# A change to a kernel

A Trainium2 kernel in Tile for eight cores. Each change is traced through the code before it is run; then its result is given, and at the end why.

## The inputs

From the reference program:

~~~python
kernel_name = 'mk_macaron_d1_jaxref_r4_ecf8da'
~~~

The reference program's inputs, by name, type and shape, before any split over the cores:

~~~text
L0_attn_x: bfloat16 [2, 1024, 512]
L0_attn_w_q: bfloat16 [512, 512]
L0_attn_w_k: bfloat16 [512, 512]
L0_attn_w_v: bfloat16 [512, 512]
L0_attn_w_o: bfloat16 [512, 512]
L0_ffn_weight: bfloat16 [512, 512]
L0_ffn_bias: bfloat16 [512]
L0_ffn_ln_gamma: bfloat16 [512]
L0_ffn_ln_beta: bfloat16 [512]
~~~

## The kernel

This version passes the check below. Parts that the changes do not touch are left out, as marked.

~~~python
import numpy as np
import ml_dtypes
import concourse.bass as bass
import concourse.tile as tile
from concourse import mybir
from concourse.libnrt import ArmIdentity
from concourse.kernels.custom_comms.operand import get_peer_info
BF = mybir.dt.bfloat16
F32 = mybir.dt.float32
I16 = mybir.dt.int16
I32 = mybir.dt.int32
AF = mybir.ActivationFunctionType
AL = mybir.AluOpType
AX = mybir.AxisListType
ET = mybir.EngineType
SHIFT = 35.0
L_LO = 1e-25
L_HI = 1e33
SCALE = float(1.0 / np.sqrt(32.0))
def input_shard_spec():
    heads = (("core_b", "hbm"), None)
    return {
        "L0_attn_x": ("core_a", None, None),
        "L0_attn_w_q": heads,
        "L0_attn_w_k": heads,
        "L0_attn_w_v": heads,
    }
def _constants():
    ident = np.eye(128, dtype=np.float32)
    rot = np.zeros((128, 128), np.float32)
    for p in range(128):
# ... lines 32 to 39 left out
    cos = np.tile(np.cos(emb).T, (4, 1))
    sin = np.tile(np.sin(emb).T, (4, 1))
# ... lines 42 to 46 left out
_BY = {}
for _k in range(128):
    _a = ArmIdentity(_k, n=128)
    _BY[_a.logical] = _a
def _peer(arm, r):
    dst = _BY[arm.logical - arm.logical % 8 + r].pa
    return get_peer_info(arm.pa, dst)
def kernel(tc, ins, outs):
# ... lines 55 to 59 left out
    out_d = outs[0]
# ... lines 61 to 67 left out
    ):
        gat = [cp.tile([128, 4, 4, 128], BF, name=f"gat{t}") for t in range(2)]
        PW = [128, 64, 64]
        crecv = [cp.tile([128, 4, PW[p]], BF, name=f"crecv{p}") for p in range(3)]
        yrecv = [cp.tile([PW[p], 8, 512], BF, name=f"yrecv{p}") for p in range(3)]
        frecv = cp.tile([1, 8, 16], F32, name="frecv")
        crecv_x = cp.tile([128, 4, 256], BF, name="crecv_x")
        yrecv_x = cp.tile([128, 8, 2, 512], BF, name="yrecv_x")
        pid = nc.sync.partition_id()
# ... lines 77 to 80 left out
        ) as cc:
            g_sem, c_sem, y_sem = cc.sems[0:2], cc.sems[2:5], (cc.sems[5:7], cc.sems[7:9], cc.sems[9:11])
            f_sem, cx_sem, yx_sem = cc.sems[11], cc.sems[12], cc.sems[13:15]
            def group_send(jobs, with_flag=False):
                total, ftotal = set(), set()
                for arm in tc.SwitchCoreId([ET.Pool], n=128):
                    me = arm.logical % 8
                    g = me // 4 * 4
                    for dst_of, src_of, sem, _ in jobs:
                        inc = 0
                        for d in (1, 2, 3, 0):
                            r = g + (me % 4 + d) % 4
                            info = _peer(arm, r)
                            cc.remote_dma(
                                dst_of(me % 4), src_of(r % 4), remote_sem=sem,
                                pid=info.peer_pid, routing_id=info.peer_routing_id,
                                dma_engine_mask=info.peer_dma_mask,
                            )
                            inc += bin(info.peer_dma_mask).count("1")
                        total.add(inc)
                    if with_flag:
                        finc = 0
                        for r in range(8):
                            info = _peer(arm, r)
                            cc.remote_dma(
                                frecv[:, me, :], flag[:], remote_sem=f_sem, pid=info.peer_pid,
                                routing_id=info.peer_routing_id, dma_engine_mask=info.peer_dma_mask,
                            )
                            finc += bin(_peer(_BY[arm.logical - me + r], me).peer_dma_mask).count("1")
                        ftotal.add(finc)
                assert len(total) == 1, total
                inc = total.pop()
                for k, (_, _, sem, bufs) in enumerate(jobs):
                    cc.wait_inc(sem, inc, acquire=bufs, expected_ns=2200)
                if with_flag:
                    assert len(ftotal) == 1, ftotal
                    cc.wait_inc(f_sem, ftotal.pop(), acquire=[frecv[:]], expected_ns=2200)
            region = tc.manual_schedule(engines={ET.PE, ET.Activation, ET.DVE})
            region.__enter__()
            wf = wp.tile([128, 4, 512], BF, name="wf")
            wv_ = ins["L0_ffn_weight"].rearrange("(o p) f -> p o f", p=128)
            cst = cp.tile([128, 256], BF, name="cst")
# ... lines 123 to 126 left out
            xs = cp.tile([128, 2, 512], BF, name="xs")
# ... lines 128 to 131 left out
            gb = cp.tile([8, 128], BF, name="gb")
            nc.sync.dma_start(out=gb[0:4, :], in_=ins["L0_ffn_ln_gamma"].rearrange("(a p) -> a p", p=128))
            nc.sync.dma_start(out=gb[4:8, :], in_=ins["L0_ffn_ln_beta"].rearrange("(a p) -> a p", p=128))
            brow0 = cp.tile([1, 512], BF, name="brow0")
            nc.sync.dma_start(out=brow0[:], in_=ins["L0_ffn_bias"].rearrange("(a p) -> a p", a=1))
            wqkv = wp.tile([128, 3, 512], BF, name="wqkv")
            for i, n in enumerate(("L0_attn_w_k", "L0_attn_w_q", "L0_attn_w_v")):
                nc.sync.dma_start(out=wqkv[:, i, :], in_=ins[n][:, :])
            trig = cp.tile([128, 2, 1024], F32, name="trig")
            tv = trig_d[:, :].rearrange("p (a t) -> p a t", a=2)
            for c in range(2):
                nc.sync.dma_start(out=trig[:, :, 512 * c : 512 * c + 512], in_=tv[:, :, 512 * c : 512 * c + 512])
            wo = wp.tile([128, 4, 512], BF, name="wo")
            nc.sync.dma_start(out=wo[:], in_=ins["L0_attn_w_o"].rearrange("(o p) f -> p o f", p=128))
            ident = cst[:, 0:128]
            rot = cst[:, 128:256]
            ones_f = cp.tile([128, 128], F32, name="ones_f")
            nc.vector.memset(ones_f[:], 1.0)
            ones_b = cp.tile([128, 128], BF, name="ones_b")
            nc.vector.memset(ones_b[:], 1.0)
            warm = cp.tile([128, 512], BF, name="warm_rhs")
            nc.vector.memset(warm[:], 0.0)
            eps2 = cp.tile([128, 1], F32, name="eps2")
            nc.vector.memset(eps2[:], 1e-10)
            eps1 = cp.tile([128, 1], F32, name="eps1")
            nc.vector.memset(eps1[:], 1e-5)
            nshift = cp.tile([128, 1], F32, name="nshift")
            nc.vector.memset(nshift[:], -SHIFT)
            mrow = cp.tile([128, 2, 128], BF, name="mrow")
            nc.gpsimd.memset(mrow[:], 0.0)
            nc.gpsimd.memset(mrow[:, 0, 64:128], 1.0)
            nc.gpsimd.memset(mrow[:, 1, 0:64], -1.0e30)
            vaug = cp.tile([128, 8, 4, 33], BF, name="vaug")
            nc.gpsimd.memset(vaug[:, :, :, 32:33], 1.0)
            def ln_stats(src, scale, eps):
                n = src.shape[0]
                st = sp.tile([n, 6], F32, name="st", tag=f"st{n}")
                mv = sp.tile([n, 2], F32, name="mv", tag=f"mv{n}")
                nc.vector.bn_stats(st[:], src)
                nc.vector.bn_aggr(mv[:], st[:])
                return rstd(mv, scale, eps)
            def rstd(mv, scale, eps):
                n = mv.shape[0]
                lnv = sp.tile([n, 1], F32, name="lnv", tag=f"lnv{n}")
                rs = sp.tile([n, 1], F32, name="rs", tag=f"rs{n}")
                nc.scalar.activation(lnv[:], mv[:, 1:2], AF.Ln, bias=eps[0:n], scale=scale)
                nc.scalar.activation(rs[:], lnv[:], AF.Exp, scale=-0.5)
                return mv, rs
            def dummy(n, where=None):
                if where is None:
                    where = pp.tile([128, 512], F32, name="warm", tag="big")[:]
                for _ in range(n):
                    nc.tensor.matmul(where, ones_b[:], warm[:], start=True, stop=True)
            def normed(src, mv, rs, tag):
                n = src.shape[0]
                xn = wk.tile([n, 512], BF, name="xn", tag=f"{tag}{n}", bufs=2)
                nc.vector.tensor_scalar(
                    out=xn[:], in0=src, scalar1=mv[:, 0:1], scalar2=rs[:], op0=AL.subtract, op1=AL.mult
                )
                return xn
            def transposed(xn, tag="m"):
                n = xn.shape[0]
                ps = pp.tile([128, 4, n], BF, name="t_ps", tag=tag)
                for ft in range(4):
                    nc.tensor.transpose(ps[:, ft, :], xn[:, ft * 128 : ft * 128 + 128], ident[0:n, 0:n])
                return ps
            asum = cp.tile([128, 3], F32, name="asum")
            junk = [wk.tile([128, 1024], BF, name=f"junk{i}", tag=f"junk{i}", bufs=1) for i in range(2)]
            wt_ps = []
            def w_transposes(os_):
                for o in os_:
                    for ft in range(4):
                        nc.tensor.transpose(
                            wt_ps[ft // 2][:, ft % 2, o * 128 : o * 128 + 128],
                            wf[:, o, ft * 128 : ft * 128 + 128], ident,
                        )
            def xt_evac(xt_ps):
                xt = wk.tile([128, 4, 128], BF, name="xt", tag="xt", bufs=2)
                for ft in range(4):
                    nc.scalar.activation(
                        xt[:, ft, :], xt_ps[:, ft, :], AF.Identity, scale=gcol[:, ft : ft + 1],
                        bias=gcol[:, 4 + ft : 5 + ft],
                    )
                return xt
            def ffn1(t, xt):
                for ft in range(4):
                    nc.tensor.matmul(ys[t][:], xt[:, ft, :], wt[:, ft, :], start=False, stop=(ft == 3))
            wti = wp.tile([128, 4, 512], I16, name="wti")
            wt = wp.tile([128, 4, 512], BF, name="wt")
            wtg = wp.tile([128, 4, 512], BF, name="wtg")
            wT = wp.tile([128, 3, 4, 128], BF, name="wT")
            wR = wp.tile([128, 2, 4, 128], BF, name="wR")
            x1 = cp.tile([128, 2, 512], BF, name="x1")
            xn2t = [cp.tile([128, 4, 128], BF, name=f"xn2t{t}") for t in range(2)]
            g_job = [
                (lambda s, t=t: gat[t][:, s], lambda r, t=t: xn2t[t][:], g_sem[t], [gat[t][:]]) for t in range(2)
            ]
            def rotated(i):
                src = wT[:, i].rearrange("p f (h a k) -> p (f h) a k", a=2, k=16)
                dst = wR[:, i].rearrange("p f (h a k) -> p (f h) a k", a=2, k=16)
                nc.vector.tensor_scalar(
                    out=dst[:, :, 0, :], in0=src[:, :, 1, :], scalar1=-1.0, scalar2=None, op0=AL.mult
                )
                nc.vector.tensor_copy(dst[:, :, 1, :], src[:, :, 0, :])
            ys = [pp.tile([128, 512], F32, name="y", tag="o") for _ in range(2)]
            spare = ys[1][:]
            dummy(7, spare)
            wt_ps += [pp.tile([128, 2, 512], BF, name="wt_ps", tag="big") for _ in range(2)]
            nc.scalar.activation(
# ... lines 241 to 243 left out
            nc.vector.tensor_reduce(
                out=asum[:, 2:3], in_=wf[:, 3, :], axis=AX.X, op=AL.add, apply_absolute_value=True
            )
            w_transposes((0, 1))
            mv0, rs0 = ln_stats(xs[:, 0, :], 1.0 + 1e-5, eps2)
            tot = pp.tile([128, 4], F32, name="tot", tag="m")
            nc.tensor.matmul(tot[:, 0:3], ones_f[:], asum[:], start=True, stop=True)
            w_transposes((2, 3))
            winv = cp.tile([128, 3], F32, name="winv")
            nc.vector.tensor_reduce(out=winv[:, 2:3], in_=tot[:, 0:3], axis=AX.X, op=AL.add)
            nc.vector.tensor_scalar(
                out=winv[:, 0:1], in0=winv[:, 2:3], scalar1=float(1.0 / (512 * 512)), scalar2=1e-5,
                op0=AL.mult, op1=AL.add,
            )
            nc.vector.reciprocal(winv[:, 1:2], winv[:, 0:1])
            gb_ps = pp.tile([128, 8], BF, name="gb_ps", tag="m")
            nc.tensor.transpose(gb_ps[:], gb[:], cst[0:8, 0:8])
            nc.tensor.matmul(ys[0][:], ident, xs[:, 0, :], start=True, stop=False)
            for ft in range(2, 4):
                nc.scalar.activation(wti[:, ft, :], wt_ps[1][:, ft % 2, :], AF.Copy, scale=winv[:, 1:2])
            xn = normed(xs[:, 0, :], mv0, rs0, "xn")
            for ft in range(2):
                nc.vector.tensor_scalar(
                    out=wti[:, ft, :], in0=wt_ps[0][:, ft, :], scalar1=winv[:, 1:2], scalar2=None, op0=AL.mult,
                )
            brow = cp.tile([1, 512], BF, name="brow")
            nc.vector.tensor_scalar(out=brow[:], in0=brow0[:], scalar1=0.5, scalar2=None, op0=AL.mult)
            gcol = cp.tile([128, 8], F32, name="gcol")
            nc.vector.tensor_scalar(out=gcol[:], in0=gb_ps[:], scalar1=0.5, scalar2=None, op0=AL.mult)
            bcol = cp.tile([128, 4], BF, name="bcol")
            nc.gpsimd.tensor_copy(bcol[:], gcol[:, 4:8])
            dummy(1, spare)
            xt_ps = transposed(xn)
            dummy(4, spare)
            nc.tensor.matmul(ys[0][:], ones_b[0:1, :], brow[:], start=False, stop=False)
            for ft in range(4):
                nc.vector.tensor_scalar(
                    out=wt[:, ft, :], in0=wti[:, ft, :], scalar1=-1.0, scalar2=1.0, op0=AL.max, op1=AL.min
                )
            xt = xt_evac(xt_ps)
            w_ps = [transposed(wqkv[:, i, :], "big") for i in range(2)]
            dummy(1, spare)
            for ft in range(4):
                nc.tensor.matmul(ys[0][:], xt[:, ft, :], wt[:, ft, :], start=False, stop=(ft == 3))
            mv1, rs1 = ln_stats(xs[:, 1, :], 1.0 + 1e-5, eps2)
            nc.scalar.copy(wT[:, 0], w_ps[0][:])
            mv2, rs2 = ln_stats(ys[0][:], 1.0, eps1)
            b_ps = pp.tile([1, 512], F32, name="b_ps", tag="m")
            nc.tensor.matmul(b_ps[:], ones_b[0:1, 0:1], brow[:], start=True, stop=False)
            for ft in range(4):
                nc.tensor.matmul(b_ps[:], bcol[:, ft : ft + 1], wt[:, ft, :], start=False, stop=(ft == 3))
            xn = normed(xs[:, 1, :], mv1, rs1, "xn")
            xt_ps = transposed(xn)
            brow_f = cp.tile([33, 512], F32, name="brow_f")
            nc.scalar.copy(brow_f[0:1, :], b_ps[:])
            brow2 = cp.tile([33, 512], BF, name="brow2")
            nc.gpsimd.memset(brow2[:], 0.0)
            nc.gpsimd.tensor_copy(brow2[0:1, :], brow_f[0:1, :])
            nc.gpsimd.tensor_tensor(out=brow2[32:33, :], in0=brow_f[0:1, :], in1=brow2[0:1, :], op=AL.subtract)
            xt = xt_evac(xt_ps)
            rotated(0)
            xn2 = normed(ys[0][:], mv2, rs2, "xn2")
            dummy(2, spare)
            xt2_ps = transposed(xn2)
            nc.vector.tensor_copy(xn2t[0][:], xt2_ps[:])
            group_send(g_job[0:1])
            nc.scalar.copy(wT[:, 1], w_ps[1][:])
            nc.tensor.matmul(ys[1][:], ident, xs[:, 1, :], start=True, stop=False)
            nc.tensor.matmul(ys[1][:], ones_b[0:1, :], brow[:], start=False, stop=False)
            ffn1(1, xt)
            w_psv = transposed(wqkv[:, 2, :], "m")
            nc.scalar.copy(wT[:, 2], w_psv[:])
            rotated(1)
            mv3, rs3 = ln_stats(ys[1][:], 1.0, eps1)
            nc.scalar.copy(x1[:, 0, :], ys[0][:])
            xn2 = normed(ys[1][:], mv3, rs3, "xn2")
            woT = wp.tile([128, 4, 512], BF, name="woT")
            def prep_wo(half):
                w_ps = pp.tile([128, 2, 512], BF, name="wo_ps", tag="m")
                for o in range(4):
                    for f in range(2):
                        ft = 2 * half + f
                        nc.tensor.transpose(
                            w_ps[:, f, o * 128 : o * 128 + 128], wo[:, o, ft * 128 : ft * 128 + 128], ident
                        )
                nc.scalar.copy(woT[:, 2 * half : 2 * half + 2, :], w_ps[:])
            prep_wo(0)
            def send_tile1():
                xt2_ps = transposed(xn2)
                nc.scalar.copy(xn2t[1][:], xt2_ps[:])
                group_send(g_job[1:2])
                prep_wo(1)
                nc.scalar.copy(x1[:, 1, :], ys[1][:])
            def prep_weight():
                for ft in range(4):
                    nc.vector.tensor_scalar(
                        out=wtg[:, ft, :], in0=wt[:, ft, :], scalar1=gcol[:, ft : ft + 1], scalar2=None, op0=AL.mult
                    )
            qk = [cp.tile([128, 1024], BF, name="kT"), cp.tile([128, 1024], BF, name="qT")]
            kT, qT = qk
            pend = {}
            def proj(which, g):
                ps = pp.tile([128, 2, 256], F32, name="pj", tag="m" if g else "big")
                for a, w in enumerate((wT,) if g else (wT, wR)):
                    for ft in range(4):
                        if g < 2:
                            tok = gat[0][:, 2 * g : 2 * g + 2, ft, :]
                        else:
                            tok = gat[1][:, :, ft, 64 * (g - 2) : 64 * (g - 2) + 64]
                        nc.tensor.matmul(ps[:, a, :], w[:, which, ft, :], tok, start=(ft == 0), stop=(ft == 3))
                if g:
                    sb = wk.tile([128, 256], BF, name="pj_sb", tag="pj_sb")
                    if g == 1:
                        nc.scalar.copy(sb[:], ps[:, 0, :])
                    else:
                        nc.vector.tensor_copy(sb[:], ps[:, 0, :])
                    pend[which, g] = (ps, sb)
                else:
                    pend[which, g] = (ps, None)
            def rope(which, g):
                ps, sb = pend.pop((which, g))
                cs = slice(256 * g, 256 * g + 256)
                if sb is not None:
                    nc.tensor.matmul(ps[:, 1, :], rot, sb[:], start=True, stop=True)
                tmp = wk.tile([128, 2, 256], F32, name="tmp", tag="tmp")
                nc.vector.tensor_tensor(out=tmp[:], in0=ps[:, 0:2, :], in1=trig[:, :, cs], op=AL.mult)
                eng = nc.gpsimd if which == 0 else nc.vector
                eng.tensor_tensor(out=qk[which][:, cs], in0=tmp[:, 0, :], in1=tmp[:, 1, :], op=AL.add)
            def vproj(g, n=2):
                ps = pp.tile([128, 4, 128], F32, name="vps", tag="o" if g < 2 else "m")
                for k in range(n):
                    for ft in range(4):
                        if g < 2:
                            nc.tensor.matmul(
                                ps[:, k, :], gat[0][:, 2 * g + k, ft, :], wT[:, 2, ft, :],
                                start=(ft == 0), stop=(ft == 3),
                            )
                            continue
                        for b in range(2):
                            nc.tensor.matmul(
                                ps[64 * b : 64 * b + 64, k, :],
                                gat[1][:, 2 * k + b, ft, 64 * (g - 2) : 64 * (g - 2) + 64],
                                wT[:, 2, ft, :], start=(ft == 0), stop=(ft == 3),
                            )
                eng = nc.scalar.copy if g < 2 else nc.vector.tensor_copy
                eng(vaug[:, 2 * g : 2 * g + n, :, 0:32], ps[:, 0:n, :].rearrange("p k (h d) -> p k h d", h=4))
            PIECES = [[(0, 1), (2, 3)], [(4, 5)], [(6, 7)]]
            ctxT = [cp.tile([128, 256 * len(g)], BF, name=f"ctxT{p}") for p, g in enumerate(PIECES)]
            CHUNKS = {
# ... lines 393 to 395 left out
            UNITS = [(grp, kts, pair) for grp in CHUNKS for kts in CHUNKS[grp] for pair in range(2)]
            o_tiles = {}
            probs = {}
            def scores(i):
                grp, kts, pair = UNITS[i]
                s_ps = pp.tile([128, 2, 512], F32, name="s_ps", tag="big")
                segs = []
                col = 0
                for kt in kts:
                    qs = [q for q in grp if q >= kt]
                    n = 128 * len(qs)
                    for hh in range(2):
                        h = 2 * pair + hh
                        hp = slice(32 * h, 32 * h + 32)
                        kc = kT[hp, kt * 128 : kt * 128 + 128]
                        c0, q0 = col, qs[0] * 128
                        if kt in grp:
                            nc.tensor.matmul(
                                s_ps[:, hh, col : col + 128], mrow[hp.start : hp.start + 1, 0, :],
                                mrow[hp.start : hp.start + 1, 1, :], start=True, stop=False,
                            )
                            nc.tensor.matmul(
                                s_ps[:, hh, col : col + 128], kc, qT[hp, q0 : q0 + 128], start=False, stop=True
                            )
                            c0, q0 = c0 + 128, q0 + 128
                        if c0 < col + n:
                            nc.tensor.matmul(
                                s_ps[:, hh, c0 : col + n], kc, qT[hp, q0 : (qs[-1] + 1) * 128], start=True, stop=True
                            )
                    for q in qs:
                        segs.append((kt, q, col))
                        col += 128
                pt = pb.tile([128, 2, 512], BF, name="pt", tag="pt")
                nc.scalar.activation(pt[:, :, 0:col], s_ps[:, :, 0:col], AF.Exp, bias=nshift[:], scale=SCALE)
                probs[i] = (pt, segs)
            def open_bank(grp):
                if grp not in o_tiles:
                    bank = pp.tile([128, 512], F32, name="o_ps", tag="o")
                    o_tiles[grp] = [bank[:, 0:264].rearrange("p (a h d) -> p a h d", a=2, h=4), 0, bank]
            def weigh(i):
                grp, kts, pair = UNITS[i]
                open_bank(grp)
                o_ps = o_tiles[grp][0]
                total = 4 * sum(q + 1 for q in grp)
                pt, segs = probs.pop(i)
                for kt, q, c0 in segs:
                    for hh in range(2):
                        h = 2 * pair + hh
                        k = o_tiles[grp][1]
                        nc.tensor.matmul(
                            o_ps[:, grp.index(q), h, :], pt[:, hh, c0 : c0 + 128], vaug[:, kt, h, :],
                            start=(k == 0), stop=(k == total - 1),
                        )
                        o_tiles[grp][1] += 1
            def keep_warm(grp, n):
                open_bank(grp)
                for _ in range(n):
                    nc.tensor.matmul(
                        o_tiles[grp][2][:, 264:512], ones_b[:], warm[:, 0:248], start=o_tiles[grp][1] == 0,
                        stop=o_tiles[grp][1] == 0,
                    )
            def to_ctx(cq, dst, split=1):
                n = cq.shape[1]
                c_ps = pp.tile([128, n, 128], BF, name="c_ps", tag="m")
                for i in range(n):
                    nc.tensor.transpose(c_ps[:, i, :], cq[:, i, :], ident)
                if split == 2:
                    nc.vector.tensor_copy(dst, c_ps[:, 0, :].rearrange("p (a t) -> p a t", a=2))
                else:
                    nc.vector.tensor_copy(dst.rearrange("p (n t) -> p n t", n=n), c_ps[:])
            eq = cp.tile([128, 4, 8], BF, name="eq")
            flag = cp.tile([1, 16], F32, name="flag")
            def normalise(k):
                grp = (2 * k, 2 * k + 1)
                o_ps = o_tiles[grp][0]
                ls = o_ps[:, :, :, 32:33]
                lc = sp.tile([128, 2, 4, 1], F32, name="lc", tag="lc")
                nc.vector.tensor_scalar(out=lc[:], in0=ls, scalar1=L_HI, scalar2=L_LO, op0=AL.min, op1=AL.max)
                rl = sp.tile([128, 2, 4, 1], F32, name="rl", tag="rl")
                nc.vector.reciprocal(rl[:], lc[:])
                cq = wk.tile([128, 2, 4, 32], BF, name="cq", tag="cq")
                nc.vector.tensor_tensor(
                    out=cq[:], in0=o_ps[:, :, :, 0:32], in1=rl[:].to_broadcast([128, 2, 4, 32]), op=AL.mult
                )
                nc.vector.tensor_tensor(
                    out=eq[:, k].rearrange("p (a b c) -> p a b c", a=2, c=1), in0=lc[:], in1=ls, op=AL.is_equal
                )
                pend["n", k] = cq
            def context(k):
                cq = pend.pop(("n", k))
                p = max(k - 1, 0)
                to_ctx(
                    cq[:].rearrange("p a h d -> p a (h d)"),
                    ctxT[p][:, 256 * (k % 2) : 256 * (k % 2) + 256] if p == 0 else ctxT[p][:],
                )
            def exact():
                ctx_x = cp.tile([128, 4, 256], BF, name="ctx_x")
                for q in range(8):
                    cqs = wk.tile([128, 1, 128], BF, name="cqs", tag="cqs", bufs=2)
                    nk = 128 * (q + 1)
                    qc = slice(128 * q, 128 * q + 128)
                    for h in range(4):
                        hp = slice(32 * h, 32 * h + 32)
                        s2 = pp.tile([128, 1024], F32, name="s2", tag="big")
# ... lines 500 to 502 left out
                        mx = sp.tile([128, 3], F32, name="mx", tag="mx", bufs=2)
# ... lines 504 to 509 left out
                        dg = wk.tile([128, 128], BF, name="dg", tag="dg", bufs=2)
# ... lines 511 to 513 left out
                        st = pp.tile([128, 1024], F32, name="sT", tag="big")
# ... lines 515 to 520 left out
                        pt = pb.tile([128, 1024], BF, name="ptx", tag="pt")
                        nc.scalar.activation(pt[:, 0:nk], st[:, 0:nk], AF.Exp, scale=SCALE)
                        o2 = pp.tile([128, 33], F32, name="o2", tag="m")
# ... lines 524 to 528 left out
                        r2 = sp.tile([128, 1], F32, name="r2", tag="r2", bufs=2)
# ... lines 530 to 538 left out
                return ctx_x
            def piece_job(p):
                w = PW[p]
                return (lambda s: crecv[p][:, s, :], lambda r: ctxT[p][:, r * w : r * w + w], c_sem[p], [crecv[p][:]])
            def project(cr, sel, t, part, o=None):
                n = cr.shape[2]
                if part == 0:
                    o = pp.tile([n, 512], F32, name="op", tag="m")
                    nc.tensor.matmul(o[:], sel, x1[:, t, :], start=True, stop=False)
                for s in ((0, 1), (2, 3))[part]:
                    nc.tensor.matmul(o[:], cr[:, s, :], woT[:, s, :], start=False, stop=(s == 3))
                return o
            def tail_norm(o):
                n = o.shape[0]
                x2 = wk.tile([n, 512], BF, name="x2", tag=f"x2{n}", bufs=2)
                mv, rs = ln_stats(o[:], 1.0 + 1e-5, eps2)
                nc.vector.tensor_copy(x2[:], o[:])
                return x2, normed(x2[:], mv, rs, "xn")
            def tail_in(state):
                x2, xn = state
                n = x2.shape[0]
                y = pp.tile([n, 512], F32, name="y2", tag="o")
                nc.tensor.matmul(y[:], ones_b[0:33, 0:n], brow2[:], start=True, stop=False)
                xt_ps = transposed(xn)
                xt = wk.tile([128, 4, n], BF, name="xt", tag=f"xt{n}", bufs=2)
                nc.vector.tensor_copy(xt[:], xt_ps[:])
                return x2, y, xt
            def tail_mm(state, fts):
                x2, y, xt = state
                for ft in fts:
                    nc.tensor.matmul(y[:], xt[:, ft, :], wtg[:, ft, :], start=False, stop=(ft == 3))
            def tail_out(state):
                x2, y, xt = state
                n = x2.shape[0]
                yo = wk.tile([n, 512], BF, name="yo", tag=f"yo{n}", bufs=2)
                nc.vector.tensor_tensor(out=yo[:], in0=y[:], in1=x2[:], op=AL.add)
                return yo
            def project_of(p, part, o=None):
                return project(crecv[p], ident if p == 0 else cst[:, 64 * (p - 1) : 64 * p], min(p, 1), part, o)
            def final(p, yo):
                w = PW[p]
                t0 = (0, 512, 768)[p]
                for arm in tc.SwitchCoreId([ET.Pool, ET.SP], n=128):
                    me = arm.logical % 8
                    info = _peer(arm, 0)
                    cc.remote_dma(
                        yrecv[p][:, me, :], yo[:], remote_sem=y_sem[p][me // 4], pid=info.peer_pid,
                        routing_id=info.peer_routing_id, dma_engine_mask=info.peer_dma_mask,
                    )
                    if me == 0:
                        for b in range(2):
                            inc = sum(
                                bin(_peer(_BY[arm.logical + 4 * b + r], 0).peer_dma_mask).count("1")
                                for r in range(4)
                            )
                            got = yrecv[p][:, 4 * b : 4 * b + 4, :]
                            cc.wait_inc(y_sem[p][b], inc, acquire=[got])
                            nc.sync.dma_start(
                                out=out_d[b, t0 : t0 + 4 * w, :].rearrange("(j p) f -> p j f", p=w), in_=got
                            )
            H = {}
            fill = {
                0: lambda: (proj(0, 2), proj(1, 2)),
                1: lambda: (rope(0, 2), rope(1, 2)),
                2: lambda: (normalise(0), keep_warm((2, 3), 1)),
                3: lambda: vproj(2),
                4: lambda: (context(0), proj(0, 3)),
                5: lambda: proj(1, 3),
                6: lambda: (normalise(1), rope(0, 3)),
                7: lambda: rope(1, 3),
                8: lambda: (context(1), group_send([piece_job(0)]), vproj(3)),
                9: lambda: (prep_weight(), keep_warm((4, 5), 2)),
                10: lambda: keep_warm((4, 5), 2),
                11: lambda: H.update(a=project_of(0, 0)),
                12: lambda: (normalise(2), project_of(0, 1, H["a"])),
                13: lambda: (context(2), group_send([piece_job(1)]), H.update(a=tail_norm(H["a"])), keep_warm((6, 7), 1)),
                14: lambda: keep_warm((6, 7), 2),
                15: lambda: H.update(a=tail_in(H["a"])),
                16: lambda: (H.update(b=project_of(1, 0)), tail_mm(H["a"], (0, 1))),
                17: lambda: (
                    tail_mm(H["a"], (2, 3)), H.update(ya=tail_out(H["a"])), final(0, H["ya"]),
                    project_of(1, 1, H["b"]),
                ),
                18: lambda: H.update(b=tail_norm(H["b"])),
            }
            proj(0, 0)
            send_tile1()
            proj(1, 0)
            rope(0, 0)
            rope(1, 0)
            proj(0, 1)
            proj(1, 1)
            rope(0, 1)
            scores(0)
            rope(1, 1)
            scores(1)
            vproj(0, 4)
            keep_warm((0, 1), 6)
            for i in range(len(UNITS)):
                if i + 2 < len(UNITS):
                    scores(i + 2)
                weigh(i)
                fill.get(i, lambda: None)()
            normalise(3)
            H["b"] = tail_in(H["b"])
            context(3)
            cnt = pp.tile([1, 32], F32, name="cnt", tag="m")
            nc.tensor.matmul(cnt[:], ones_b[:, 0:1], eq[:].rearrange("p a b -> p (a b)"), start=True, stop=True)
            bad = sp.tile([1, 1], F32, name="bad")
            nc.vector.tensor_reduce(out=bad[:], in_=cnt[:], axis=AX.X, op=AL.add)
            nc.vector.tensor_scalar(
                out=flag[:], in0=bad[:].to_broadcast([1, 16]), scalar1=4095.5, scalar2=None, op0=AL.is_lt
            )
            group_send([piece_job(2)], with_flag=True)
            tail_mm(H["b"], range(4))
            final(1, tail_out(H["b"]))
            dummy(6)
            o = project_of(2, 0)
            project_of(2, 1, o)
            state = tail_norm(o)
            dummy(7)
            state = tail_in(state)
            tail_mm(state, range(4))
            yC = tail_out(state)
            anybad = sp.tile([1, 1], F32, name="anybad")
            nc.vector.tensor_reduce(
                out=anybad[:], in_=frecv[:].rearrange("p a b -> p (a b)"), axis=AX.X, op=AL.add
            )
            flag_i = sp.tile([1, 1], I32, name="flag_i")
            nc.vector.tensor_copy(flag_i[:], anybad[:])
            final(2, yC)
            v = nc.values_load(flag_i[:])
            with tc.If(v > 0):
                ctx_x = exact()
                group_send([(lambda s: crecv_x[:, s, :], lambda r: ctx_x[:, r, :], cx_sem, [crecv_x[:]])])
                y_x = cp.tile([128, 2, 512], BF, name="y_x")
                for t in range(2):
# ... lines 676 to 682 left out
                for arm in tc.SwitchCoreId([ET.Pool, ET.SP], n=128):
# ... lines 684 to 689 left out
                    if me == 0:
                        for b in range(2):
# ... lines 692 to 695 left out
                            got = yrecv_x[:, 4 * b : 4 * b + 4]
                            cc.wait_inc(yx_sem[b], inc, acquire=[got])
                            for t0, w, rows, t in ((0, 128, 0, 0), (512, 64, 0, 1), (768, 64, 64, 1)):
                                nc.sync.dma_start(
# ... lines 700 to 704 left out
~~~

## The check

Each version is built for the chip and then run in the instruction-level simulator with its race detector on. The run must end, and the outputs must be finite and agree with the reference within bounds. A version can fail by a data race, a semaphore race, a deadlock, NaN or inf, wrong values, a read of memory that it has not written, or a refusal by the build. The simulator fills memory that was never written with NaN and refuses most reads of bytes that still belong to an earlier tile. Tile gives a tile its slot at its first write; tiles of one tag take their slots in the order in which the code first writes them, while other ready work may be reordered; a deadlock over slots is found when the kernel is built. The race detector takes semaphore waits and drains, with what follows from them, as order. Queue order serves between TensorE's matmuls and transposes, except in the row-tile case below; on another engine it does not order a compute instruction's write after an earlier compute instruction's read, whatever the distance. It also counts as data races, when nothing orders them, two engines on one PSUM bank and 32-partition quadrant, reads included; two matmuls from different row tiles of one tiling mode into one bank and quadrant; and two Pool instructions in which different Q7 cores both read or both write the same 16 partitions, the cores being counted from each operand's start partition. A wait on an engine's compute instruction covers its earlier compute instructions. Most reads of SBUF or PSUM bytes last written under another tensor's name are refused, padding included.

## Change 1, to the kernel above

~~~diff
--- before.py
+++ after.py
@@ -16,6 +16,9 @@
 SHIFT = 35.0
 L_LO = 1e-25
 L_HI = 1e33
+LN_EPS = 1e-5
+EPS_LL = 1e-10 / (1.0 + 1e-5)
+HALF_LL = 0.5 * (1.0 + 1e-5) ** -0.5
 SCALE = float(1.0 / np.sqrt(32.0))
 def input_shard_spec():
     heads = (("core_b", "hbm"), None)
@@ -108,8 +111,8 @@
                             )
                             finc += bin(_peer(_BY[arm.logical - me + r], me).peer_dma_mask).count("1")
                         ftotal.add(finc)
-                assert len(total) == 1, total
-                inc = total.pop()
+                inc = total.pop() if jobs else 0
+                assert not total, total
                 for k, (_, _, sem, bufs) in enumerate(jobs):
                     cc.wait_inc(sem, inc, acquire=bufs, expected_ns=2200)
                 if with_flag:
@@ -151,10 +154,6 @@
             nc.vector.memset(ones_b[:], 1.0)
             warm = cp.tile([128, 512], BF, name="warm_rhs")
             nc.vector.memset(warm[:], 0.0)
-            eps2 = cp.tile([128, 1], F32, name="eps2")
-            nc.vector.memset(eps2[:], 1e-10)
-            eps1 = cp.tile([128, 1], F32, name="eps1")
-            nc.vector.memset(eps1[:], 1e-5)
             nshift = cp.tile([128, 1], F32, name="nshift")
             nc.vector.memset(nshift[:], -SHIFT)
             mrow = cp.tile([128, 2, 128], BF, name="mrow")
@@ -163,19 +162,16 @@
             nc.gpsimd.memset(mrow[:, 1, 0:64], -1.0e30)
             vaug = cp.tile([128, 8, 4, 33], BF, name="vaug")
             nc.gpsimd.memset(vaug[:, :, :, 32:33], 1.0)
-            def ln_stats(src, scale, eps):
+            def ln_stats(src, eps):
                 n = src.shape[0]
                 st = sp.tile([n, 6], F32, name="st", tag=f"st{n}")
                 mv = sp.tile([n, 2], F32, name="mv", tag=f"mv{n}")
+                rs = sp.tile([n, 1], F32, name="rs", tag=f"rs{n}")
                 nc.vector.bn_stats(st[:], src)
                 nc.vector.bn_aggr(mv[:], st[:])
-                return rstd(mv, scale, eps)
-            def rstd(mv, scale, eps):
-                n = mv.shape[0]
-                lnv = sp.tile([n, 1], F32, name="lnv", tag=f"lnv{n}")
-                rs = sp.tile([n, 1], F32, name="rs", tag=f"rs{n}")
-                nc.scalar.activation(lnv[:], mv[:, 1:2], AF.Ln, bias=eps[0:n], scale=scale)
-                nc.scalar.activation(rs[:], lnv[:], AF.Exp, scale=-0.5)
+                nc.gpsimd.tensor_scalar(
+                    out=rs[:], in0=mv[:, 1:2], scalar1=eps, scalar2=-0.5, op0=AL.add, op1=AL.pow
+                )
                 return mv, rs
             def dummy(n, where=None):
                 if where is None:
@@ -195,6 +191,24 @@
                 for ft in range(4):
                     nc.tensor.transpose(ps[:, ft, :], xn[:, ft * 128 : ft * 128 + 128], ident[0:n, 0:n])
                 return ps
+            def halves(xn, tag="m"):
+                n = xn.shape[0]
+                out = []
+                for hf in range(2):
+                    ps = pp.tile([128, 2, n], BF, name="t_ps", tag=tag)
+                    for f in range(2):
+                        ft = 2 * hf + f
+                        nc.tensor.transpose(ps[:, f, :], xn[:, ft * 128 : ft * 128 + 128], ident[0:n, 0:n])
+                    out.append(ps)
+                return out
+            def normed_halves(src, mv, rs, tag):
+                n = src.shape[0]
+                xn = wk.tile([n, 512], BF, name="xn", tag=f"{tag}{n}", bufs=2)
+                for c in (slice(0, 256), slice(256, 512)):
+                    nc.vector.tensor_scalar(
+                        out=xn[:, c], in0=src[:, c], scalar1=mv[:, 0:1], scalar2=rs[:], op0=AL.subtract, op1=AL.mult
+                    )
+                return xn
             asum = cp.tile([128, 3], F32, name="asum")
             junk = [wk.tile([128, 1024], BF, name=f"junk{i}", tag=f"junk{i}", bufs=1) for i in range(2)]
             wt_ps = []
@@ -245,7 +259,7 @@
                 out=asum[:, 2:3], in_=wf[:, 3, :], axis=AX.X, op=AL.add, apply_absolute_value=True
             )
             w_transposes((0, 1))
-            mv0, rs0 = ln_stats(xs[:, 0, :], 1.0 + 1e-5, eps2)
+            mv0, rs0 = ln_stats(xs[:, 0, :], EPS_LL)
             tot = pp.tile([128, 4], F32, name="tot", tag="m")
             nc.tensor.matmul(tot[:, 0:3], ones_f[:], asum[:], start=True, stop=True)
             w_transposes((2, 3))
@@ -269,54 +283,79 @@
             brow = cp.tile([1, 512], BF, name="brow")
             nc.vector.tensor_scalar(out=brow[:], in0=brow0[:], scalar1=0.5, scalar2=None, op0=AL.mult)
             gcol = cp.tile([128, 8], F32, name="gcol")
-            nc.vector.tensor_scalar(out=gcol[:], in0=gb_ps[:], scalar1=0.5, scalar2=None, op0=AL.mult)
+            nc.vector.tensor_scalar(out=gcol[:, 0:4], in0=gb_ps[:, 0:4], scalar1=HALF_LL, scalar2=None, op0=AL.mult)
+            nc.vector.tensor_scalar(out=gcol[:, 4:8], in0=gb_ps[:, 4:8], scalar1=0.5, scalar2=None, op0=AL.mult)
             bcol = cp.tile([128, 4], BF, name="bcol")
             nc.gpsimd.tensor_copy(bcol[:], gcol[:, 4:8])
             dummy(1, spare)
-            xt_ps = transposed(xn)
+            xt_ps = halves(xn)
             dummy(4, spare)
             nc.tensor.matmul(ys[0][:], ones_b[0:1, :], brow[:], start=False, stop=False)
-            for ft in range(4):
+            def clip(ft):
                 nc.vector.tensor_scalar(
                     out=wt[:, ft, :], in0=wti[:, ft, :], scalar1=-1.0, scalar2=1.0, op0=AL.max, op1=AL.min
                 )
-            xt = xt_evac(xt_ps)
+            xt = wk.tile([128, 4, 128], BF, name="xt", tag="xt", bufs=2)
+            for ft in range(2):
+                nc.scalar.activation(
+                    xt[:, ft, :], xt_ps[0][:, ft, :], AF.Identity, scale=gcol[:, ft : ft + 1],
+                    bias=gcol[:, 4 + ft : 5 + ft],
+                )
+            clip(0)
+            clip(1)
+            for ft in range(2, 4):
+                nc.vector.tensor_scalar(
+                    out=xt[:, ft, :], in0=xt_ps[1][:, ft - 2, :], scalar1=gcol[:, ft : ft + 1],
+                    scalar2=gcol[:, 4 + ft : 5 + ft], op0=AL.mult, op1=AL.add,
+                )
+            clip(2)
+            clip(3)
             w_ps = [transposed(wqkv[:, i, :], "big") for i in range(2)]
             dummy(1, spare)
             for ft in range(4):
                 nc.tensor.matmul(ys[0][:], xt[:, ft, :], wt[:, ft, :], start=False, stop=(ft == 3))
-            mv1, rs1 = ln_stats(xs[:, 1, :], 1.0 + 1e-5, eps2)
+            mv1, rs1 = ln_stats(xs[:, 1, :], EPS_LL)
             nc.scalar.copy(wT[:, 0], w_ps[0][:])
-            mv2, rs2 = ln_stats(ys[0][:], 1.0, eps1)
+            xn = normed(xs[:, 1, :], mv1, rs1, "xn")
+            mv2, rs2 = ln_stats(ys[0][:], LN_EPS)
+            xt_ps = transposed(xn, "big")
+            xt = xt_evac(xt_ps)
+            xn2 = normed_halves(ys[0][:], mv2, rs2, "xn2")
+            dummy(4, spare)
+            xt2_ps = halves(xn2)
+            nc.vector.tensor_copy(xn2t[0][:, 0:2, :], xt2_ps[0][:])
+            nc.vector.tensor_copy(xn2t[0][:, 2:4, :], xt2_ps[1][:])
+            group_send(g_job[0:1])
+            nc.tensor.matmul(ys[1][:], ident, xs[:, 1, :], start=True, stop=False)
+            nc.tensor.matmul(ys[1][:], ones_b[0:1, :], brow[:], start=False, stop=False)
+            ffn1(1, xt)
+            w_psv = transposed(wqkv[:, 2, :], "m")
+            nc.vector.tensor_copy(wT[:, 1], w_ps[1][:])
+            rotated(0)
+            mv3, rs3 = ln_stats(ys[1][:], LN_EPS)
+            nmr = sp.tile([128, 1], F32, name="nmr")
+            nc.vector.tensor_scalar(
+                out=nmr[:], in0=mv3[:, 0:1], scalar1=rs3[:], scalar2=-1.0, op0=AL.mult, op1=AL.mult
+            )
+            rotated(1)
+            nc.scalar.copy(wT[:, 2], w_psv[:])
             b_ps = pp.tile([1, 512], F32, name="b_ps", tag="m")
             nc.tensor.matmul(b_ps[:], ones_b[0:1, 0:1], brow[:], start=True, stop=False)
             for ft in range(4):
                 nc.tensor.matmul(b_ps[:], bcol[:, ft : ft + 1], wt[:, ft, :], start=False, stop=(ft == 3))
-            xn = normed(xs[:, 1, :], mv1, rs1, "xn")
-            xt_ps = transposed(xn)
+            xn2 = wk.tile([128, 512], BF, name="xn", tag="xn2128", bufs=2)
+            nc.scalar.activation(xn2[:], ys[1][:], AF.Identity, scale=rs3[:], bias=nmr[:])
+            xt2_ps = transposed(xn2)
+            nc.scalar.copy(xn2t[1][:], xt2_ps[:])
+            group_send(g_job[1:2])
             brow_f = cp.tile([33, 512], F32, name="brow_f")
-            nc.scalar.copy(brow_f[0:1, :], b_ps[:])
+            nc.vector.tensor_copy(brow_f[0:1, :], b_ps[:])
             brow2 = cp.tile([33, 512], BF, name="brow2")
             nc.gpsimd.memset(brow2[:], 0.0)
             nc.gpsimd.tensor_copy(brow2[0:1, :], brow_f[0:1, :])
             nc.gpsimd.tensor_tensor(out=brow2[32:33, :], in0=brow_f[0:1, :], in1=brow2[0:1, :], op=AL.subtract)
-            xt = xt_evac(xt_ps)
-            rotated(0)
-            xn2 = normed(ys[0][:], mv2, rs2, "xn2")
-            dummy(2, spare)
-            xt2_ps = transposed(xn2)
-            nc.vector.tensor_copy(xn2t[0][:], xt2_ps[:])
-            group_send(g_job[0:1])
-            nc.scalar.copy(wT[:, 1], w_ps[1][:])
-            nc.tensor.matmul(ys[1][:], ident, xs[:, 1, :], start=True, stop=False)
-            nc.tensor.matmul(ys[1][:], ones_b[0:1, :], brow[:], start=False, stop=False)
-            ffn1(1, xt)
-            w_psv = transposed(wqkv[:, 2, :], "m")
-            nc.scalar.copy(wT[:, 2], w_psv[:])
-            rotated(1)
-            mv3, rs3 = ln_stats(ys[1][:], 1.0, eps1)
             nc.scalar.copy(x1[:, 0, :], ys[0][:])
-            xn2 = normed(ys[1][:], mv3, rs3, "xn2")
+            nc.scalar.copy(x1[:, 1, :], ys[1][:])
             woT = wp.tile([128, 4, 512], BF, name="woT")
             def prep_wo(half):
                 w_ps = pp.tile([128, 2, 512], BF, name="wo_ps", tag="m")
@@ -326,14 +365,7 @@
                         nc.tensor.transpose(
                             w_ps[:, f, o * 128 : o * 128 + 128], wo[:, o, ft * 128 : ft * 128 + 128], ident
                         )
-                nc.scalar.copy(woT[:, 2 * half : 2 * half + 2, :], w_ps[:])
-            prep_wo(0)
-            def send_tile1():
-                xt2_ps = transposed(xn2)
-                nc.scalar.copy(xn2t[1][:], xt2_ps[:])
-                group_send(g_job[1:2])
-                prep_wo(1)
-                nc.scalar.copy(x1[:, 1, :], ys[1][:])
+                nc.vector.tensor_copy(woT[:, 2 * half : 2 * half + 2, :], w_ps[:])
             def prep_weight():
                 for ft in range(4):
                     nc.vector.tensor_scalar(
@@ -551,7 +583,7 @@
             def tail_norm(o):
                 n = o.shape[0]
                 x2 = wk.tile([n, 512], BF, name="x2", tag=f"x2{n}", bufs=2)
-                mv, rs = ln_stats(o[:], 1.0 + 1e-5, eps2)
+                mv, rs = ln_stats(o[:], EPS_LL)
                 nc.vector.tensor_copy(x2[:], o[:])
                 return x2, normed(x2[:], mv, rs, "xn")
             def tail_in(state):
@@ -581,21 +613,24 @@
                 for arm in tc.SwitchCoreId([ET.Pool, ET.SP], n=128):
                     me = arm.logical % 8
                     info = _peer(arm, 0)
-                    cc.remote_dma(
-                        yrecv[p][:, me, :], yo[:], remote_sem=y_sem[p][me // 4], pid=info.peer_pid,
-                        routing_id=info.peer_routing_id, dma_engine_mask=info.peer_dma_mask,
-                    )
-                    if me == 0:
-                        for b in range(2):
-                            inc = sum(
-                                bin(_peer(_BY[arm.logical + 4 * b + r], 0).peer_dma_mask).count("1")
-                                for r in range(4)
-                            )
-                            got = yrecv[p][:, 4 * b : 4 * b + 4, :]
-                            cc.wait_inc(y_sem[p][b], inc, acquire=[got])
-                            nc.sync.dma_start(
-                                out=out_d[b, t0 : t0 + 4 * w, :].rearrange("(j p) f -> p j f", p=w), in_=got
-                            )
+                    if me:
+                        cc.remote_dma(
+                            yrecv[p][:, me, :], yo[:], remote_sem=y_sem[p][me // 4], pid=info.peer_pid,
+                            routing_id=info.peer_routing_id, dma_engine_mask=info.peer_dma_mask,
+                        )
+                        continue
+                    nc.sync.dma_start(out=out_d[0, t0 : t0 + w, :], in_=yo[:])
+                    for b in range(2):
+                        lo = 1 - b
+                        inc = sum(
+                            bin(_peer(_BY[arm.logical + 4 * b + r], 0).peer_dma_mask).count("1")
+                            for r in range(lo, 4)
+                        )
+                        got = yrecv[p][:, 4 * b + lo : 4 * b + 4, :]
+                        cc.wait_inc(y_sem[p][b], inc, acquire=[got])
+                        nc.sync.dma_start(
+                            out=out_d[b, t0 + lo * w : t0 + 4 * w, :].rearrange("(j p) f -> p j f", p=w), in_=got
+                        )
             H = {}
             fill = {
                 0: lambda: (proj(0, 2), proj(1, 2)),
@@ -603,26 +638,22 @@
                 2: lambda: (normalise(0), keep_warm((2, 3), 1)),
                 3: lambda: vproj(2),
                 4: lambda: (context(0), proj(0, 3)),
-                5: lambda: proj(1, 3),
-                6: lambda: (normalise(1), rope(0, 3)),
-                7: lambda: rope(1, 3),
-                8: lambda: (context(1), group_send([piece_job(0)]), vproj(3)),
-                9: lambda: (prep_weight(), keep_warm((4, 5), 2)),
-                10: lambda: keep_warm((4, 5), 2),
-                11: lambda: H.update(a=project_of(0, 0)),
-                12: lambda: (normalise(2), project_of(0, 1, H["a"])),
-                13: lambda: (context(2), group_send([piece_job(1)]), H.update(a=tail_norm(H["a"])), keep_warm((6, 7), 1)),
-                14: lambda: keep_warm((6, 7), 2),
-                15: lambda: H.update(a=tail_in(H["a"])),
-                16: lambda: (H.update(b=project_of(1, 0)), tail_mm(H["a"], (0, 1))),
-                17: lambda: (
-                    tail_mm(H["a"], (2, 3)), H.update(ya=tail_out(H["a"])), final(0, H["ya"]),
-                    project_of(1, 1, H["b"]),
-                ),
-                18: lambda: H.update(b=tail_norm(H["b"])),
+                5: lambda: (proj(1, 3), normalise(1)),
+                6: lambda: (rope(0, 3), context(1), group_send([piece_job(0)])),
+                7: lambda: (rope(1, 3), prep_weight()),
+                8: lambda: vproj(3),
+                9: lambda: keep_warm((4, 5), 2),
+                10: lambda: H.update(a=project_of(0, 0)),
+                11: lambda: (project_of(0, 1, H["a"]), normalise(2), H.update(a=tail_norm(H["a"]))),
+                12: lambda: (context(2), group_send([piece_job(1)]), keep_warm((6, 7), 1)),
+                13: lambda: H.update(a=tail_in(H["a"])),
+                14: lambda: tail_mm(H["a"], (0, 1)),
+                15: lambda: (tail_mm(H["a"], (2, 3)), H.update(ya=tail_out(H["a"])), final(0, H["ya"])),
+                16: lambda: keep_warm((6, 7), 3),
+                17: lambda: H.update(b=project_of(1, 0)),
+                18: lambda: project_of(1, 1, H["b"]),
             }
             proj(0, 0)
-            send_tile1()
             proj(1, 0)
             rope(0, 0)
             rope(1, 0)
@@ -633,15 +664,17 @@
             rope(1, 1)
             scores(1)
             vproj(0, 4)
-            keep_warm((0, 1), 6)
+            prep_wo(0)
+            prep_wo(1)
             for i in range(len(UNITS)):
                 if i + 2 < len(UNITS):
                     scores(i + 2)
                 weigh(i)
                 fill.get(i, lambda: None)()
             normalise(3)
-            H["b"] = tail_in(H["b"])
+            dummy(2)
             context(3)
+            group_send([piece_job(2)])
             cnt = pp.tile([1, 32], F32, name="cnt", tag="m")
             nc.tensor.matmul(cnt[:], ones_b[:, 0:1], eq[:].rearrange("p a b -> p (a b)"), start=True, stop=True)
             bad = sp.tile([1, 1], F32, name="bad")
@@ -649,17 +682,38 @@
             nc.vector.tensor_scalar(
                 out=flag[:], in0=bad[:].to_broadcast([1, 16]), scalar1=4095.5, scalar2=None, op0=AL.is_lt
             )
-            group_send([piece_job(2)], with_flag=True)
+            group_send([], with_flag=True)
+            H["b"] = tail_norm(H["b"])
+            dummy(4)
+            H["b"] = tail_in(H["b"])
             tail_mm(H["b"], range(4))
             final(1, tail_out(H["b"]))
-            dummy(6)
+            dummy(2)
             o = project_of(2, 0)
             project_of(2, 1, o)
-            state = tail_norm(o)
-            dummy(7)
-            state = tail_in(state)
-            tail_mm(state, range(4))
-            yC = tail_out(state)
+            dummy(5)
+            mv, rs = ln_stats(o[:], EPS_LL)
+            xn = normed_halves(o[:], mv, rs, "xn")
+            x2 = wk.tile([64, 512], BF, name="x2", tag="x264", bufs=2)
+            nc.scalar.copy(x2[:], o[:])
+            ya = [pp.tile([64, 256], F32, name="y2", tag="o") for _ in range(2)]
+            for hf in range(2):
+                c = slice(256 * hf, 256 * hf + 256)
+                nc.tensor.matmul(ya[hf][:], ones_b[0:33, 0:64], brow2[:, c], start=True, stop=False)
+            xt_ps = halves(xn, "big")
+            xt = wk.tile([128, 4, 64], BF, name="xt", tag="xt64", bufs=2)
+            nc.vector.tensor_copy(xt[:, 0:2, :], xt_ps[0][:])
+            nc.vector.tensor_copy(xt[:, 2:4, :], xt_ps[1][:])
+            yC = wk.tile([64, 512], BF, name="yo", tag="yo64", bufs=2)
+            for hf in range(2):
+                c = slice(256 * hf, 256 * hf + 256)
+                nc.tensor.matmul(ya[hf][:], ident[0:64, 0:64], x2[:, c], start=False, stop=False)
+            for hf in range(2):
+                c = slice(256 * hf, 256 * hf + 256)
+                for ft in range(4):
+                    nc.tensor.matmul(ya[hf][:], xt[:, ft, :], wtg[:, ft, c], start=False, stop=(ft == 3))
+            nc.scalar.copy(yC[:, 0:256], ya[0][:])
+            nc.vector.tensor_copy(yC[:, 256:512], ya[1][:])
             anybad = sp.tile([1, 1], F32, name="anybad")
             nc.vector.tensor_reduce(
                 out=anybad[:], in_=frecv[:].rearrange("p a b -> p (a b)"), axis=AX.X, op=AL.add
~~~

### Trace

1. Hunks in order.
 - Constants `LN_EPS`, `EPS_LL`, `HALF_LL`.
 - `group_send`: popping `total`, now allowing `jobs == []`.
 - `eps1`, `eps2` and `rstd` go; `ln_stats` takes `rs` from `nc.gpsimd.tensor_scalar` (add, pow).
 - New `halves` (two PSUM tiles, tag passed in) and `normed_halves` (tag `xn…`).
 - `gcol` in two writes; the first `xt` split over ACT and DVE.
 - Tile 1 and QKV preparation reordered; `xt_ps` on "big"; `nmr` added; `brow_f`, `brow2` later.
 - `send_tile1` dissolved; `prep_wo` evacuated by DVE, called after `vproj(0, 4)`.
 - `final`: core 0 stores its own `yo`, slices and counts change.
 - `fill` reordered; the opening `keep_warm((0, 1), 6)` removed.
 - The end: `group_send` split into piece 2 and flag, `tail_norm(H["b"])` later, last tail in two [64, 256] "o" tiles.

2. `group_send`. With one job, `total` has one element if all arms agree; the pop leaves it empty and `assert not total` holds, as `len(total) == 1` did. With `jobs == []`, `inc` is 0 and the job loop is empty, so only `f_sem` is waited on. Each of `c_sem[2]` and `f_sem` still has one wait and one set of increments. No count changes.

3. Norm arithmetic. Formerly (var·(1+1e-5) + 1e-10)^-0.5. Now (var + 1e-10/(1+1e-5))^-0.5, which is larger by (1+1e-5)^0.5. `HALF_LL` carries the inverse into `gcol[:, 0:4]`, which feeds both `xt` and `wtg`. The bias half keeps 0.5, and `bcol` reads only 4:8. The attention norm uses `LN_EPS` with scale 1, as before. The values agree.
 Operands: `mv` and `rs` are SBUF fp32, so Pool touches no PSUM. The Trainium skill lists no restriction on pow for this engine.

4. Do removed names survive? `eps1`, `eps2` and `rstd` have no printed use left. `exact` and part of the `tc.If` body are left out; nothing is concluded about them.

5. PSUM slots in the prologue, taking two slots per tag as the tightest reading (the pool line is left out).
 - "m": `tot`, `gb_ps`, then the first `halves` pair. `tot` is read by the `winv` reduce and `gb_ps` by both `gcol` writes, all earlier in the code.
 - "big": `wt_ps` twice, `w_ps` twice, then `xt_ps = transposed(xn, "big")`. Does the last find a slot while `w_ps[1]` lives? `nc.scalar.copy(wT[:, 0], w_ps[0][:])` stands before it, so one slot is free.
 - "m" again: two `xt2_ps`, copied by DVE; `w_psv` takes one slot, `b_ps` the other; `transposed(xn2)` takes `w_psv`'s after `nc.scalar.copy(wT[:, 2], w_psv[:])`, which precedes `xn2` on ACT. `proj(0, 1)` and `proj(1, 1)` follow the `brow_f` and `xn2t[1]` copies.
 Every first write waits on a reader earlier in the code. No cycle.

6. Tile 1. `dummy(4, spare)` writes `ys[1]` before `ident`, `xs[:, 1, :]` with `start=True`. `nmr` is mean·rs·(-1), and ACT computes ys·rs + nmr, the same as (ys-mean)·rs. `rotated(0)` and `rotated(1)` follow their `wT` copies on DVE or ACT. `x1[:, 0]` and `x1[:, 1]` are written before `vproj(0, 4)` takes an "o" slot, so `ys` is released.

7. The main loop. `CHUNKS` is left out. With at most 512 columns per head, pairs (0,1), (2,3), (4,5), (6,7) need 1, 2, 3, 4 chunks, giving units 0-1, 2-5, 6-11, 12-19, which fits the old fill positions.
 - `normalise(1)` in fill 5 follows weigh(5), the last of its group; `normalise(2)` in fill 11 follows weigh(11).
 - `scores(12)` is issued at i=10; `rope(0, 3)` and `rope(1, 3)` are in fills 6 and 7. `vproj(3)` in fill 8 precedes weigh(12).
 - "m": fill 5 holds proj(0,3) and proj(1,3). In fill 6 `rope(0, 3)` frees one before `context(1)` needs it. Fill 10 holds `op`; fill 11's `tail_norm` releases it. Fill 17 holds `op` for b while `context(3)` and then `cnt` take the other slot in turn.
 - "o": (4,5) opens at weigh(6) after `normalise(0)`; (6,7) at weigh(12) after `normalise(1)`; `y2` in fill 13 after `normalise(2)`; it is released in fill 15.
 - `keep_warm((6, 7), 3)` in fill 16 has a nonzero count, so `start` is False and columns 264:512 leave the probability sums alone. Removing the opening `keep_warm((0, 1), 6)` leaves weigh(0) to open the bank with `k == 0`.
 All slots close.

8. Exchange order. `project_of(0, …)` waits for `crecv[0]`, sent in fill 6; `project_of(1, …)` for piece 1, sent in fill 12. The `rs` of each tail on Pool depends only on pieces sent earlier by all cores. A Pool stream stalled there withholds only later messages, which no earlier piece needs. No cross-core cycle appears.

9. `final`. For b=0, `lo` is 1: peers 1..3 increment, slots 1:4 are acquired, rows t0+w to t0+4w go out as j=3. For b=1, `lo` is 0: peers 4..7, slots 4:8, j=4. Core 0's rows t0 to t0+w come straight from `yo` of shape [w, 512]. Core 0 no longer sends to itself, and its bits left the sum with it. Rows are disjoint and each byte of `got` has a remote writer.

10. The last tail. `ya[0]` and `ya[1]` follow `normalise(3)` and `tail_out(H["b"])`, so "o" has two free slots. Each bank sees one `start=True` (K=33), then the identity with `x2` (K=64), then four K=128 products; all start at row 0, so no different row tiles arise. PSUM rules in the Trainium skill clear bits per bank, and the halves have separate banks. ACT reads `ya[0]`, DVE `ya[1]`: no shared bank. ACT's `x2` copy and DVE's reads of `o` share one tile, whose pairs the scheduler serialises. The sum brow2 + x2 + xt·wtg matches the old `tail_out`.

11. Pool neighbours. `brow2[32:33, :]` is written from operands at partition 0, so core 0 writes partition 32. Its RAW on `tensor_copy` also covers the memset. Is it ordered against the next full-width Pool write? `rs3` comes before it, since `nmr` (DVE) waits for `rs3`, the `brow_f` copy follows on DVE, and the triple waits for that copy. Afterwards comes `rope(0, 0)`, where core 2 writes partitions 32-47 of `kT`. Previously two `group_send` calls stood between in code order; now none does. The bytes differ (`kT` against `brow2`), and the printed lines do not show whether Pool receives a wait or drain here. This stays open as a possible data race, not an established one.

12. Weighing. Slots, counts, values and row indices all close. The riskiest new access is `transposed(xn, "big")` with `w_ps[1]` still live, closed by `nc.scalar.copy(wT[:, 0], w_ps[0][:])`. The one unresolved point is the Pool pair in step 11, on disjoint bytes. The forecast is a pass, with a data race as the leading alternative.

Verdict before the run: it passes the check (chance of passing: 69 in 100).

### Result

The version was refused by the build.

~~~text
AssertionError: tensor_scalar on nc.gpsimd: op0=add and op1=pow must each be one of bypass, add, subtract, mult, max, min, is_equal, is_gt, is_ge, is_le, is_lt, the Pool engine's TENSOR_SCALAR op set (neuron-cc: NCC_IXCG966 "Instruction engine check failed (Pool)"; a bit-vector op pair is a Vector-engine-only form there, NCC_IBIR766). not_equal and the bit-vector ops run on nc.vector.tensor_scalar; divide, pow, mod and abs_max on neither engine's tensor_scalar
~~~

## Trying a fix

The build refuses the `nc.gpsimd.tensor_scalar` in `ln_stats`: `op0=AL.add` is in the listed Pool set, `op1=AL.pow` is not. The change put that call in place of `rstd`, whose Ln and Exp activations gave the inverse root; step 3 accepted pow only for want of a listed restriction. The message also excludes pow from the Vector engine's `tensor_scalar`, so changing the engine is no cure. All calls of `ln_stats` share this one line, and no other printed line uses pow. A repair must supply (var + eps)^-0.5 with eps equal to `EPS_LL` or `LN_EPS`, because `HALF_LL` already carries the factor. Ln with an eps column as bias and scale 1.0, then Exp with scale -0.5, gives exactly that, so the callers can stay as they are.

~~~diff
--- before.py
+++ after.py
@@ -155,4 +155,8 @@
             warm = cp.tile([128, 512], BF, name="warm_rhs")
             nc.vector.memset(warm[:], 0.0)
+            eps2 = cp.tile([128, 1], F32, name="eps2")
+            nc.vector.memset(eps2[:], EPS_LL)
+            eps1 = cp.tile([128, 1], F32, name="eps1")
+            nc.vector.memset(eps1[:], LN_EPS)
             nshift = cp.tile([128, 1], F32, name="nshift")
             nc.vector.memset(nshift[:], -SHIFT)
@@ -170,7 +174,8 @@
                 nc.vector.bn_stats(st[:], src)
                 nc.vector.bn_aggr(mv[:], st[:])
-                nc.gpsimd.tensor_scalar(
-                    out=rs[:], in0=mv[:, 1:2], scalar1=eps, scalar2=-0.5, op0=AL.add, op1=AL.pow
-                )
+                lnv = sp.tile([n, 1], F32, name="lnv", tag=f"lnv{n}")
+                ecol = eps1 if eps == LN_EPS else eps2
+                nc.scalar.activation(lnv[:], mv[:, 1:2], AF.Ln, bias=ecol[0:n], scale=1.0)
+                nc.scalar.activation(rs[:], lnv[:], AF.Exp, scale=-0.5)
                 return mv, rs
             def dummy(n, where=None):
~~~

No pow is left, and both activations have forms that the starting kernel already ran. The `lnv` tiles and two eps columns return the space that the change had freed. ACT now waits for tile statistics in its fixed order, but every such wait is on earlier code or an earlier piece, so no cycle appears. The main risk is a hidden second fault: the Pool write of `brow2[32:33, :]` beside the `kT` add of `rope(0, 0)`, with no printed wait between them. Chance of passing: 62 in 100.

The patched version passed the check.

The run confirms the cause: with Ln and Exp in `ln_stats` the build accepts the kernel and the check passes, though the patched version was not run on a chip. The patch cures the fault for the check. It gives up the part of the change that took the inverse root off ScalarE and ran it on Pool. The feared race around `brow2[32:33, :]` was not reported.

## Why change 1 failed

The deciding rule is that both ops of a Pool tensor_scalar must come from the set that the build accepts; the message prints that set. Before the change these lines were safe because `rstd` took the inverse root with two ScalarE activations, so no printed tensor_scalar on any engine used `AL.pow`.

On a chip. The build refuses this version, so no program exists and nothing reaches a chip.

The trace in hindsight. Step 3 went wrong. It checked the algebra of `EPS_LL` and `HALF_LL` and the operands' memory, then passed the instruction with "The Trainium skill lists no restriction on pow for this engine". That took finding no restriction for permission: the op pair was never tested as an instruction Pool must have. The printed Pool arithmetic of the earlier kernel used memset, copy, add and subtract only, which made the pair unproven.

Step 11's open suspicion about `brow2[32:33, :]` is not borne out for the patched version, which leaves the `brow2` lines and `rope` alone and passed. That version no longer has the Pool instruction behind `rs3` that step 11 used for its order, so the run does not test that argument. Step 11's "the triple waits for that copy" is too broad: the memset of `brow2` reads nothing, and only the two lines after it read `brow_f`. Step 12 then called the Pool pair "the one unresolved point", although step 3 had left the op pair untested.

To carry over. When a change moves arithmetic to another engine's tensor_scalar, check op0 and op1 each against that engine's accepted op set; an ALU op name such as `AL.pow` existing in the enum does not make it legal there, and neither does having found no rule against it.
